# Two-layer vision transformer tower with two mixture-of-experts feed-forward blocks

A Trainium2 kernel in raw Bass, and a series of changes to it. Each change is traced through the code, then its result is given.

The kernel runs 512 tokens of 64 features as four chunks of 128 in two halves, each engine following its own program. PE writes matmul and transpose results to the eight PSUM banks, addressed by `bank(h, i)` or by number in `ps`; ACT and DVE evacuate them, DVE computes the norm statistics, and Pool raises the variances to the power -0.5 and prepares constants and weight remainders. Named semaphores order one engine against another: each producer raises its counter on the instruction that completes a piece, and the consumer waits for a count. The first expert block loops over `HC` = 11 column blocks through a ring of `RING` = 5 slots. Its weights and activations are split into a copy and a remainder, so that `split`, `split_down`, `hgh` and `hgl` order ACT, Pool and PE.

## The inputs

The reference program's inputs, by name, type and shape:

~~~text
x: float32 [8, 3, 128, 128]
L0_tok_conv_w: float32 [64, 3, 16, 16]
L0_tok_conv_b: float32 [64]
L0_tok_ln_w: float32 [64]
L0_tok_ln_b: float32 [64]
L0_tok_qkv_w: float32 [192, 64]
L0_tok_qkv_b: float32 [192]
L0_tok_proj_w: float32 [64, 64]
L0_tok_proj_b: float32 [64]
L0_tok_ff_w1: float32 [256, 64]
L0_tok_ff_b1: float32 [256]
L0_tok_ff_w2: float32 [64, 256]
L0_tok_ff_b2: float32 [64]
L0_attn_Wq: float32 [64, 64]
L0_attn_bq: float32 [64]
L0_attn_Wk: float32 [64, 64]
L0_attn_bk: float32 [64]
L0_attn_Wv: float32 [64, 64]
L0_attn_bv: float32 [64]
L0_ffn_ln1_w: float32 [64]
L0_ffn_ln2_w: float32 [64]
L0_ffn_wq: float32 [64, 64]
L0_ffn_wk: float32 [32, 64]
L0_ffn_wv: float32 [32, 64]
L0_ffn_wo: float32 [64, 64]
L0_ffn_router_w: float32 [8, 64]
L0_ffn_w1: float32 [8, 170, 64]
L0_ffn_w2: float32 [8, 64, 170]
L0_ffn_w3: float32 [8, 170, 64]
L1_attn_Wqkv: float32 [192, 64]
L1_attn_ln1_g: float32 [64]
L1_attn_ln1_b: float32 [64]
L1_attn_W1: float32 [64, 64]
L1_attn_b1: float32 [64]
L1_attn_W2: float32 [64, 64]
L1_attn_b2: float32 [64]
L1_attn_ln2_g: float32 [64]
L1_attn_ln2_b: float32 [64]
L1_ffn_gate_w: float32 [64, 8]
L1_ffn_gate_b: float32 [8]
L1_ffn_w1: float32 [8, 64, 256]
L1_ffn_b1: float32 [8, 256]
L1_ffn_w2: float32 [8, 256, 64]
L1_ffn_b2: float32 [8, 64]
~~~

## The kernel

This version passes the check below. Parts that the changes do not touch are left out, as marked.

~~~python
from contextlib import ExitStack
import numpy as np
import concourse.bass as bass
from concourse import mybir
F32 = mybir.dt.float32
F32R = mybir.dt.float32r
BF16 = mybir.dt.bfloat16
U32 = mybir.dt.uint32
ALU = mybir.AluOpType
ACT = mybir.ActivationFunctionType
AX_X = mybir.AxisListType.X
P = 128
B, D, N = 8, 64, 64
T = B * N
NC = T // P
KC = 3 * 16 * 16 // P
HF = 256
NE = 8
HID = int(8 / 3 * D)
HC = -(-NE * HID // P)
HALF = T // 2
CAP = -(-5 * T // (4 * NE))
NEG = -1e30
COMB_DVE = (1, 2, 3, 4, 5, 7)
NORMS = ["emb", "pre_attn", "pre_ffn", "rms", "pre_l1", "l1a", "l1b", "pre_moe"]
KEEP_CLOCK = {
    ("in_conv", 0): (24, 1),
}
RING = 5
LEAD = 3
LAG = 3
PAT_PARTS = [slice(0, 2), slice(2, 4), slice(4, KC)]
FLOAT_MAX = float(np.finfo(np.float32).max)
INF_TO = 1e4
def layout(parts):
    at, n = {}, 0
    for name, width in parts:
        at[name] = (n, n + width)
        n += width
    return at, n
ROWS, ROWS_N = layout([("ln_w", D), ("ln_b", D), ("pe", D), ("ff_b2", D), ("ln1_g", D), ("ln1_b", D),
                       ("ln2_g", D), ("ln2_b", D)])
COLS, COLS_N = layout([("conv_b", 1), ("ff_b2", 1), ("ln1_w", 1), ("ln2_w", 1), ("moe_b1", 2 * NE)])
# ... lines 44 to 47 left out
CON, CON_N = layout([("ident", P), ("mask8", 8), ("vmask8", D), ("mask4", 4), ("vmask4", D), ("cos", N),
                     ("sin", N), ("causal", N), ("pair", P), ("bm", 72), ("iota8", NE), ("slots", CAP),
                     ("slotid", 1), ("expert", NE)])
def vit_tower(nc: bass.Bass, pat, wconv, rows, cols, w65, w64, ff2, f13, fw2, m1, m2, mb2, con, sel, tri, out):
    with ExitStack() as ctx:
        def sb(name, shape, dt=F32):
            return ctx.enter_context(nc.sbuf_tensor(name, shape, dt))
        def sem(name):
            return ctx.enter_context(nc.semaphore(name))
        ps = ctx.enter_context(nc.psum_tensor("ps", [P, 8, 512], F32))
# ... lines 58 to 68 left out
        def row(name):
            return rows_s[:, ROWS[name][0]:ROWS[name][1]]
        def col(name, n=P):
            return cols_s[0:n, COLS[name][0]:COLS[name][1]]
        def w5(name):
            return w65_s[:, W65[name][0]:W65[name][1]]
        def w4(name):
            return w64_s[:, W64[name][0]:W64[name][1]]
        def con_(name, n=P):
            return con_s[0:n, CON[name][0]:CON[name][1]]
# ... lines 79 to 87 left out
        def stats_tiles(name):
            return sb(name + "_st", [P, NC, 6]), sb(name + "_mv", [P, NC, 2]), sb(name + "_ve", [P, NC, 2]), \
                sb(name + "_rs", [P, NC, 2])
# ... lines 91 to 149 left out
        with ExitStack() as first_stages:
            def early(name, shape, dt=F32):
                return first_stages.enter_context(nc.sbuf_tensor(name, shape, dt))
# ... lines 153 to 202 left out
        with ExitStack() as first_experts:
            def moe(name, shape, dt=F32):
                return first_experts.enter_context(nc.sbuf_tensor(name, shape, dt))
# ... lines 206 to 213 left out
        hid = sb("hid", [P, NE, 2, CAP])
        ybf = sb("ybf", [CAP, NE, D])
        ybs = sb("ybs", [CAP, NE, 2, D], F32R)
        ylow = sb("ylow", [P, NC, D])
        y7 = sb("y7", [P, NC, D])
        finite = sb("finite", [P, NC, D], U32)
        above = sb("above", [P, NC, D])
        below = sb("below", [P, NC, D])
        ynum = sb("ynum", [P, NC, D])
        h6 = sb("h6", [P, NC, D])
        in_conv, in_pat, in_small, in_w, in_big = sem("in_conv"), [sem("in_pat%d" % n) for n in range(len(PAT_PARTS))], \
            sem("in_small"), sem("in_w"), sem("in_big")
        out_stored = sem("out_stored")
        dve_step, act_step, pool_step = sem("dve_step"), sem("act_step"), sem("pool_step")
        S = {}
        for name in """split_down k8_copy q8_copy pT8_act flT hid_dve combT_pool prob ylow idle late_setup hgh hgl setup mconst conv_ps conv_f conv_t h0 h0_ps h0T ff1a_ps g0
            ff2a_ps fT qk8_ps v8_ps k8 k8x v8 s8_ps s8 p8 pT8_ps pT8 o8_ps o8 o8T_ps o8T proj_ps h1 h1T_ps
            h1T ff1b_ps g1 ff2b_ps h2 n2 n2T_ps n2T aqk_ps av_ps aqk av sa_ps sa pa paT_ps paT oa_ps h3 r3
            r3T_ps r3T q4_ps k4_ps v4_ps q4bd k4x v4 s4_ps s4 p4 pT4_ps pT4 o4_ps o4 o4T_ps o4T wo_ps x4 fl
            flT_ps fs rt_ps lse lexp gpart gT_ps gT split a_ps b_ps gc_ps asil sb hgb moe_ps moeT moeTb_ps h4
            x5 x5T_ps x5T lq_ps lkv_ps eq ek phq phk kv_ps kv t5_ps y5 x1 x1T_ps x1T l1h_ps g5 l1y_ps y6 x7
            x7T_ps x7T g_ps lse1 lex1 oh1b cum_ps disp bufT_ps bufT code cod_ps codb combT hid_ps hid y_ps
            ybs comb_ps h6 variance rstd""".split():
            S[name] = sem(name)
        block = ctx.enter_context(nc.Block())
        def norm_count(name, h):
            return 2 * NORMS.index(name) + h + 1
        def half(h):
            return slice(h * HALF, (h + 1) * HALF)
        def chunks(h):
            return slice(2 * h, 2 * h + 2)
        def tok(c):
            return slice(c * P, (c + 1) * P)
        def bank(h, i):
            return ps[:, 4 * h + i, :]
        @block.sync
        def _(sp):
# ... lines 251 to 259 left out
            sp.dma_start(f13_s[:], f13).then_inc(in_big, 16)
            sp.dma_start(m1_s[:], m1).then_inc(in_big, 16)
            sp.dma_start(fw2_s[:], fw2).then_inc(in_big, 16)
            sp.dma_start(sel_f[:], sel).then_inc(in_big, 16)
            sp.dma_start(m2_s[:], m2).then_inc(in_big, 16)
# ... lines 265 to 272 left out
        def _(pool):
            pool.memset(mhalf[:], -0.5).then_inc(S["mconst"], 1)
            pool.memset(q_bd[:], 0.0)
            pool.memset(q4_bd[:], 0.0).then_inc(S["setup"], 1)
            def rsqrt(name, n):
                for h in range(2):
                    pool.wait_ge(S["variance"], norm_count(name, h))
                    ve, rs = ln[name][2], ln[name][3]
                    pool.tensor_tensor(rs[:, chunks(h), 0:n], ve[:, chunks(h), 0:n],
                                       mhalf[:, 0:2 * n].rearrange("p (c n) -> p c n", n=n),
                                       ALU.pow).then_inc(S["rstd"], 1)
            pool.wait_ge(S["mconst"], 1)
            rsqrt("emb", 1)
            pool.wait_ge(in_big, 16 * 7)
            pool.tensor_copy(sel_s[:], sel_f[:])
            pool.tensor_copy(tri_s[:], tri_f[:]).then_inc(S["split"], 1)
            pool.wait_ge(S["split"], 2)
            for j in range(2):
                pool.tensor_tensor(f13l[:, j], f13_s[:, j], f13h[:, j], ALU.subtract)
            pool.wait_ge(S["split_down"], 1)
            pool.tensor_tensor(fw2s[:, :, 1], fw2_s[:], fw2s[:, :, 0], ALU.subtract)
            pool.tensor_tensor(m1l[:], m1_s[:], m1h[:], ALU.subtract).then_inc(S["split"], 1)
            rsqrt("pre_attn", 1)
            rsqrt("pre_ffn", 2)
            rsqrt("rms", 1)
            pool.memset(v1[:], 0.0).then_inc(S["late_setup"], 1)
            for n, tile in enumerate((x1T, g5, x7T)):
                pool.wait_ge(S["late_setup"], n + 1)
                pool.memset(tile[D:D + 1, :], 1.0).then_inc(S["late_setup"], 1)
            pool.wait_ge(S["late_setup"], 4)
            for i in range(HC):
                pool.wait_ge(S["hgh"], i + 1)
                if i >= RING:
                    pool.wait_ge(S["moe_ps"], i - RING + 1)
                pool.tensor_tensor(hgs[:, i % RING, 1], hgb[:, i % RING], hgs[:, i % RING, 0],
                                   ALU.subtract).then_inc(S["hgl"], 1)
            rsqrt("pre_l1", 1)
            rsqrt("l1a", 1)
            rsqrt("l1b", 1)
            rsqrt("pre_moe", 1)
            pool.wait_ge(S["codb"], 1)
            for e in range(NE):
                if e not in COMB_DVE:
                    pool.tensor_scalar(combT[:, e], codb[:], con_("slotid", CAP), float(128 * e), ALU.subtract,
                                       ALU.is_equal).then_inc(S["combT_pool"], 1)
        @block.vector
        def _(dve):
            steps = [0]
            def link(ins):
                steps[0] += 1
                ins.then_inc(dve_step, 1)
                dve.wait_ge(dve_step, steps[0])
            def stats(name, src, h, eps):
                st, mv_, ve, _ = ln[name]
                for c in range(2 * h, 2 * h + 2):
                    last = dve.bn_stats(st[:, c, :], src[:, c - 2 * h, :])
                link(last)
                for c in range(2 * h, 2 * h + 2):
                    last = dve.bn_aggr(mv_[:, c, :], st[:, c, :])
                link(last)
                dve.tensor_scalar(ve[:, chunks(h), 0:1], mv_[:, chunks(h), 1:2], eps, None,
                                  ALU.add).then_inc(S["variance"], 1)
            def mean(name, c):
                return ln[name][1][:, c, 0:1]
            def rstd(name, c, i=0):
                return ln[name][3][:, c, i:i + 1]
            dve.memset(spare[:], 0.0)
            dve.memset(idle[:], 0.0).then_inc(S["idle"], 1)
            for tile in (h0T, fT, o8T):
                dve.memset(tile[D:D + 1, :], 1.0)
            dve.memset(v8[:, :, :, 16:18], 0.0)
            link(dve.memset(v4[:, :, :, 32:34], 0.0))
            for i in range(2):
                dve.memset(v8[i * N:(i + 1) * N, :, :, 16 + i:17 + i], 1.0)
                last = dve.memset(v4[i * N:(i + 1) * N, :, :, 32 + i:33 + i], 1.0)
            last.then_inc(S["setup"], 1)
            dve.wait_ge(in_small, 32)
            link(dve.tensor_tensor(lnb_pe[:], row("ln_b"), row("pe"), ALU.add))
            for h in range(2):
                dve.wait_ge(S["conv_t"], h + 1)
                stats("emb", bank(h, 1)[:, 0:P].rearrange("p (c d) -> p c d", c=2), h, 1e-5)
            for h in range(2):
# ... lines 355 to 360 left out
                for c in range(2 * h, 2 * h + 2):
                    last = dve.scalar_tensor_tensor(h0[:, c, :], yn[:, c, :], rstd("emb", c), lnb_pe[:], ALU.mult,
                                                    ALU.add)
                last.then_inc(S["h0"], 1)
            dve.wait_ge(S["setup"], 2)
            for h in range(2):
                dve.wait_ge(S["k8_copy"], h + 1)
                dve.tensor_tensor(k8x[:, chunks(h)],
                                  k8[:, chunks(h), :].unsqueeze(2).to_broadcast([P, 2, 8, N]),
# ... lines 370 to 376 left out
            for c in range(NC):
# ... lines 378 to 381 left out
                dve.tensor_tensor(s8[:, c], src, mx8[:, c, :].unsqueeze(2).to_broadcast([P, 8, N]),
                                  ALU.subtract).then_inc(S["s8"], 1)
            for c in range(0, NC, 2):
                dve.wait_ge(S["pT8_ps"], c + 1)
# ... lines 386 to 394 left out
            for h in range(2):
                dve.wait_ge(S["proj_ps"], h + 1)
                dve.tensor_tensor(h1[:, chunks(h)], bank(h, 1)[:, 0:P].rearrange("p (c d) -> p c d", c=2),
                                  h0[:, chunks(h)], ALU.add).then_inc(S["h1"], 1)
            for h in range(2):
                dve.wait_ge(S["h1"], h + 1)
# ... lines 401 to 489 left out
            for c in range(NC):
# ... lines 491 to 494 left out
                dve.tensor_tensor(s4[:, c], s4[:, c], mx4[:, c, :].unsqueeze(2).to_broadcast([P, 4, N]),
                                  ALU.subtract).then_inc(S["s4"], 1)
            for c in range(NC):
                dve.wait_ge(S["o4_ps"], 2 * (c // 2) + 2)
# ... lines 499 to 524 left out
            for h in range(2):
                dve.wait_ge(S["flT_ps"], h + 1)
                dve.tensor_scalar(flT[:, half(h)], bank(h, 0)[:, 0:HALF], col("ln2_w"), None, ALU.mult).then_inc(
                    S["flT"], 1)
            for h in range(2):
                dve.wait_ge(S["flT"], h + 1)
                link(dve.tensor_copy(fs[:, half(h)], flT[:, half(h)]))
                dve.tensor_tensor(fs[D:P, half(h)], flT[D:P, half(h)], fs[D:P, half(h)],
                                  ALU.subtract).then_inc(S["fs"], 1)
            dve.wait_ge(S["rt_ps"], 1)
            src = ps[:, 1, 0:NC * NE].rearrange("p (c e) -> p c e", c=NC)
            for c in range(NC):
                last = dve.max(top8[:, c, :], src[:, c, :])
            link(last)
            dve.tensor_tensor(lse[:], src, top8[:, :, 0:1].to_broadcast([P, NC, 8]), ALU.subtract).then_inc(S["lse"], 1)
            for c in range(NC):
                last = dve.max_index(topi[:, c, :], top8[:, c, :], src[:, c, :])
# ... lines 542 to 554 left out
            link(dve.tensor_copy(gpart[:, :, 0], gat[:]))
            dve.tensor_tensor(gpart[:, :, 1], gat[:], gpart[:, :, 0], ALU.subtract).then_inc(S["gpart"], 1)
            def product(i):
                dve.wait_ge(S["asil"], i + 1)
                dve.wait_ge(S["b_ps"], i + 1)
                if i >= RING:
                    dve.wait_ge(S["hgl"], i - RING + 1)
                dve.tensor_tensor(hgb[:, i % RING], asil[:, i % 2], ps[:, (3, 7)[i % 2], :],
                                  ALU.mult).then_inc(S["sb"], 1)
            for i in range(LEAD):
                product(i)
            for i in range(HC):
                dve.wait_ge(S["sb"], i + 1)
                dve.wait_ge(S["gc_ps"], i + 1)
                dve.tensor_tensor(hgb[:, i % RING], hgb[:, i % RING], ps[:, (1, 5)[i % 2], :],
                                  ALU.mult).then_inc(S["hgb"], 1)
                if i + LEAD < HC:
                    product(i + LEAD)
            for h in range(2):
                link(dve.tensor_tensor(hx[:, chunks(h)], h3[:, chunks(h)], x4[:, chunks(h)], ALU.add))
            for h in range(2):
                dve.wait_ge(S["moeTb_ps"], h + 1)
                src = bank(h, 1)[:, 0:2 * P].rearrange("p (c w d) -> p c w d", c=2, w=2)
                link(dve.tensor_tensor(h4a[:, chunks(h)], src[:, :, 0, :], hx[:, chunks(h)], ALU.add))
                link(dve.tensor_tensor(h4[:, chunks(h)], src[:, :, 1, :], h4a[:, chunks(h)], ALU.add))
                stats("pre_l1", h4[:, chunks(h)], h, 1e-5)
            for h in range(2):
                dve.wait_ge(S["rstd"], norm_count("pre_l1", h))
                for c in range(2 * h, 2 * h + 2):
                    last = dve.tensor_scalar(x5[:, c], h4[:, c], mean("pre_l1", c), rstd("pre_l1", c),
                                             ALU.subtract, ALU.mult)
                last.then_inc(S["x5"], 1)
            dve.wait_ge(S["late_setup"], 1)
            for i in range(2):
                last = dve.memset(v1[i * N:(i + 1) * N, :, i, D:72], 1.0)
            link(last)
            for h in range(2):
                dve.wait_ge(S["lkv_ps"], h + 1)
                src = bank(h, 1)[:, 0:256].rearrange("p (c w d) -> p c w d", c=2, w=2)
                dve.wait_ge(S["ek"], h + 1)
                for i in range(2):
                    rr = slice(i * N, (i + 1) * N)
                    dve.tensor_copy(v1[rr, chunks(h), i, 0:D], src[rr, :, 1, :])
                dve.scalar_tensor_tensor(phk[:, chunks(h)], ek[:, chunks(h)], 1.0, rk[:, chunks(h)], ALU.min,
                                         ALU.add).then_inc(S["phk"], 1)
# ... lines 600 to 635 left out
            for h in range(2):
                cs = chunks(h)
                dve.wait_ge(S["rstd"], norm_count("l1b", h))
                for c in range(2 * h, 2 * h + 2):
                    last = dve.scalar_tensor_tensor(yn6[:, c], y6[:, c], mean("l1b", c), row("ln2_g"),
                                                    ALU.subtract, ALU.mult)
                link(last)
                for c in range(2 * h, 2 * h + 2):
                    last = dve.scalar_tensor_tensor(h5[:, c], yn6[:, c], rstd("l1b", c), h4b[:, c], ALU.mult,
                                                    ALU.add)
                link(last)
                stats("pre_moe", h5[:, cs], h, 1e-5)
            for h in range(2):
                cs = chunks(h)
                dve.wait_ge(S["rstd"], norm_count("pre_moe", h))
                for c in range(2 * h, 2 * h + 2):
                    last = dve.tensor_scalar(x7[:, c], h5[:, c], mean("pre_moe", c), rstd("pre_moe", c),
                                             ALU.subtract, ALU.mult)
                last.then_inc(S["x7"], 1)
                dve.wait_ge(S["x7"], h + 1)
                link(dve.tensor_copy(x7s[:, cs, 0], x7[:, cs]))
                link(dve.tensor_tensor(x7s[:, cs, 1], x7[:, cs], x7s[:, cs, 0], ALU.subtract))
            for h in range(2):
                cs = chunks(h)
                dve.wait_ge(S["g_ps"], h + 1)
                src = bank(h, 0)[:, 0:16].rearrange("p (c e) -> p c e", c=2)
                for c in range(2):
                    last = dve.max(top1[:, 2 * h + c, :], src[:, c, :])
                link(last)
                dve.tensor_tensor(lse1[:, cs], src, top1[:, cs, 0:1].to_broadcast([P, 2, 8]),
                                  ALU.subtract).then_inc(S["lse1"], 1)
                for c in range(2):
                    last = dve.max_index(toi1[:, 2 * h + c, :], top1[:, 2 * h + c, :], src[:, c, :])
                link(last)
                link(dve.tensor_copy(tof1[:, cs], toi1[:, cs]))
                iota = con_("iota8").unsqueeze(1).to_broadcast([P, 2, 8])
                link(dve.tensor_tensor(oh1[:, cs], iota, tof1[:, cs, 0:1].to_broadcast([P, 2, 8]), ALU.is_equal))
                dve.tensor_copy(oh1b[:, cs], oh1[:, cs]).then_inc(S["oh1b"], 1)
            for h in range(2):
                cs = chunks(h)
                dve.wait_ge(S["cum_ps"], h + 1)
                link(dve.tensor_tensor(posn[:, cs], bank(h, 1)[:, 0:16].rearrange("p (c e) -> p c e", c=2),
# ... lines 678 to 688 left out
            link(dve.tensor_reduce(lsu1[:], lex1[:], AX_X, ALU.add))
            dve.reciprocal(prob[:], lsu1[:]).then_inc(S["prob"], 1)
            dve.wait_ge(S["cod_ps"], 1)
            dve.tensor_copy(codb[:], ps[0:CAP, 3, :]).then_inc(S["codb"], 1)
            dve.wait_ge(S["codb"], 1)
            def slot_columns(eng, e):
                return eng.tensor_scalar(combT[:, e], codb[:], con_("slotid", CAP), float(128 * e), ALU.subtract,
                                         ALU.is_equal)
            def hidden(e):
                dve.wait_ge(S["hid_ps"], e + 1)
                k = COLS["moe_b1"][0] + 2 * e + 1
                dve.tensor_scalar(hid[:, e, 1], ps[:, (2, 6)[e % 2], 0:CAP], cols_s[:, k:k + 1], 0.0, ALU.add,
                                  ALU.max).then_inc(S["hid_dve"], 1)
            for e in range(NE):
                hidden(e)
                if e in COMB_DVE:
                    slot_columns(dve, e).then_inc(S["combT"], 1)
            for i in range(2):
# ... lines 707 to 710 left out
                link(dve.tensor_copy(ybs[:, es, 0], ybf[:, es]))
                dve.tensor_tensor(ybs[:, es, 1], ybf[:, es], ybs[:, es, 0], ALU.subtract).then_inc(S["ybs"], 1)
            for h in range(2):
                cs = chunks(h)
                dve.wait_ge(S["ylow"], h + 1)
                for c in range(2):
                    last = dve.scalar_tensor_tensor(y7[:, 2 * h + c], ps[:, (1, 7)[h], c * P:c * P + D],
# ... lines 718 to 724 left out
                link(dve.copy_predicated(ynum[:, cs], finite[:, cs], y7[:, cs]))
                dve.tensor_tensor(h6[:, cs], ynum[:, cs], h5[:, cs], ALU.add).then_inc(S["h6"], 1)
        @block.scalar
        def _(act):
            def evac(dst, src, ready, n, done, bias=None):
                act.wait_ge(S[ready], n)
                if bias is None:
                    act.activation(dst, src, ACT.Copy).then_inc(S[done], 1)
                else:
                    act.activation(dst, src, ACT.Identity, bias=bias).then_inc(S[done], 1)
            def load_table(func):
                act.activation(spare[:, 1:2], spare[:, 0:1], func).then_inc(act_step, 1)
                loads[0] += 1
                act.wait_ge(act_step, loads[0])
            loads = [0]
            act.wait_ge(S["idle"], 1)
            load_table(ACT.Gelu_apprx_tanh)
            act.wait_ge(in_conv, 32)
# ... lines 743 to 746 left out
            for h in range(2):
                act.wait_ge(S["ff1a_ps"], h + 1)
                act.activation(g0[:, :, half(h)], bank(h, 3).rearrange("p (j t) -> p j t", j=2),
                               ACT.Gelu_apprx_tanh).then_inc(S["g0"], 1)
            load_table(ACT.Exp)
            for h in range(2):
                evac(fT[0:D, half(h)], bank(h, 0)[0:D, 0:HALF], "ff2a_ps", h + 1, "fT", col("ff_b2", D))
            act.wait_ge(S["setup"], 2)
            for h in range(2):
                act.wait_ge(S["qk8_ps"], h + 1)
                pq = bank(h, 1).rearrange("p (w c i t) -> p w c i t", w=2, c=2, i=2)
                for w, dst in ((1, lambda rr, i: k8[rr, chunks(h), :]),
                               (0, lambda rr, i: q_bd[rr, chunks(h), i * N:(i + 1) * N])):
                    for i in range(2):
                        rr = slice(i * D, (i + 1) * D)
                        last = act.activation(dst(rr, i), pq[rr, w, :, i, :], ACT.Copy)
                    last.then_inc(S["k8_copy" if w else "q8_copy"], 1)
            act.wait_ge(in_big, 16 * 7)
            for j in range(2):
                last = act.activation(f13h[:, j], f13_s[:, j], ACT.Copy)
            last.then_inc(S["split"], 1)
            for c in range(NC):
                act.wait_ge(S["s8"], c + 1)
                act.activation(s8[:, c], s8[:, c], ACT.Exp).then_inc(S["p8"], 1)
            for c in range(1, NC, 2):
                evac(pT8[:, c], bank(c // 2, 2).rearrange("p (g t) -> p g t", g=4), "pT8_ps", c + 1, "pT8_act")
            act.activation(fw2s[:, :, 0], fw2_s[:], ACT.Copy)
            act.activation(m1h[:], m1_s[:], ACT.Copy).then_inc(S["split_down"], 1)
            load_table(ACT.Gelu_apprx_tanh)
            for h in range(2):
                evac(o8T[0:D, half(h)], bank(h, 0)[0:D, 0:HALF], "o8T_ps", h + 1, "o8T")
            for h in range(2):
                evac(h0T[0:D, half(h)], bank(h, 2)[0:D, 0:HALF], "h1T_ps", h + 1, "h1T")
            for h in range(2):
                act.wait_ge(S["ff1b_ps"], h + 1)
                act.activation(g0[:, :, half(h)], bank(h, 3).rearrange("p (j t) -> p j t", j=2),
                               ACT.Gelu_apprx_tanh).then_inc(S["g1"], 1)
            load_table(ACT.Exp)
            for h in range(2):
                evac(fT[0:D, half(h)], bank(h, 1)[0:D, 0:HALF], "n2T_ps", h + 1, "n2T")
            for h in range(2):
                evac(aqk[:, :, half(h)], bank(h, 2)[0:D, :].rearrange("p (w t) -> p w t", w=2), "aqk_ps", h + 1, "aqk")
            for h in range(2):
# ... lines 790 to 807 left out
            def silu(i):
                act.wait_ge(S["a_ps"], i + 1)
                if i >= 2:
                    act.wait_ge(S["sb"], i - 1)
                act.activation(asil[:, i % 2], ps[:, (0, 4)[i % 2], :], ACT.Silu).then_inc(S["asil"], 1)
            def first_part(i):
                act.wait_ge(S["hgb"], i + 1)
                if i >= RING:
                    act.wait_ge(S["moe_ps"], i - RING + 1)
                act.activation(hgs[:, i % RING, 0], hgb[:, i % RING], ACT.Copy).then_inc(S["hgh"], 1)
            silu(0)
            silu(1)
# ... lines 820 to 829 left out
            for h in range(2):
                act.activation(moeT[:, half(h)], ps[:, 6, half(h)], ACT.Copy).then_inc(S["moeT"], 1)
            for h in range(2):
                evac(x5T[:, half(h)], bank(h, 3)[0:D, 0:HALF], "x5T_ps", h + 1, "x5T")
# ... lines 834 to 844 left out
            for h in range(2):
                act.wait_ge(S["l1h_ps"], h + 1)
                act.activation(g5[0:D, half(h)], bank(h, 1)[0:D, 0:HALF], ACT.Gelu).then_inc(S["g5"], 1)
            load_table(ACT.Exp)
            for h in range(2):
# ... lines 850 to 853 left out
            for i in range(2):
                act.wait_ge(S["bufT_ps"], i + 1)
                act.activation(bufT[:, 4 * i:4 * i + 4], ps[:, (2, 6)[i], 0:4 * CAP].rearrange("p (e s) -> p e s", e=4),
                               ACT.Copy).then_inc(S["bufT"], 1)
            for e in range(NE):
                act.wait_ge(S["hid_ps"], e + 1)
                k = COLS["moe_b1"][0] + 2 * e
                act.activation(hid[:, e, 0], ps[:, (0, 4)[e % 2], 0:CAP], ACT.Relu,
                               bias=cols_s[:, k:k + 1]).then_inc(S["hid"], 1)
            act.wait_ge(S["prob"], 1)
            for h in range(2):
                act.wait_ge(S["comb_ps"], h + 1)
                for c in range(2):
                    last = act.activation(ylow[:, 2 * h + c], ps[:, (1, 7)[h], c * P + D:(c + 1) * P], ACT.Copy,
                                          scale=prob[:, 2 * h + c:2 * h + c + 1])
                last.then_inc(S["ylow"], 1)
        @block.tensor
        def _(pe):
            def flip(dst, src, n=P):
                return pe.transpose(dst, src, con_s[0:n, 0:n])
            def keep_clock(awaited, i):
                n, b = KEEP_CLOCK.get((awaited, i), (0, 0))
                for _ in range(n):
                    pe.matmul(ps[:, b, 0:HALF], idle[:, 0:P], idle[:, 0:HALF], start=True, stop=True)
            pe.wait_ge(S["idle"], 1)
            keep_clock("in_conv", 0)
            pe.wait_ge(in_conv, 32)
            for n, at in enumerate(PAT_PARTS):
                pe.wait_ge(in_pat[n], 16)
                for h in range(2):
# ... lines 884 to 886 left out
                    if at.stop == KC:
                        last.then_inc(S["conv_ps"], 1)
            keep_clock("in_small", 0)
            pe.wait_ge(in_small, 32)
            for h in range(2):
                keep_clock("conv_f", h)
                pe.wait_ge(S["conv_f"], h + 1)
                for c in range(2):
                    last = flip(bank(h, 1)[:, c * D:(c + 1) * D], conv_f[:, tok(2 * h + c)], D)
                last.then_inc(S["conv_t"], 1)
            def rows_to_features(h, b, src, ready, done, need=None):
                keep_clock(ready, h)
                pe.wait_ge(S[ready], need if need else h + 1)
                for c in range(2):
                    last = flip(bank(h, b)[0:D, tok(c)], src[:, 2 * h + c, :])
                last.then_inc(S[done], 1)
# ... lines 903 to 905 left out
            pe.wait_ge(in_w, 48)
            pe.wait_ge(S["setup"], 2)
            def ff1(h, src, ready, done):
                keep_clock(ready, h)
                pe.wait_ge(S[ready], h + 1)
                for j in range(2):
                    last = pe.matmul(bank(h, 3)[:, j * HALF:(j + 1) * HALF], w5("ff1")[:, j * P:(j + 1) * P],
                                     src[:, half(h)], start=True, stop=True)
                last.then_inc(S[done], 1)
            for h in range(2):
                ff1(h, h0T, "h0T", "ff1a_ps")
            for h in range(2):
                keep_clock("g0", h)
                pe.wait_ge(S["g0"], h + 1)
                for j in range(2):
                    last = pe.matmul(bank(h, 0)[0:D, 0:HALF], ff2_s[:, j, :], g0[:, j, half(h)],
# ... lines 922 to 935 left out
            for c in range(NC):
                keep_clock("k8x", c)
                pe.wait_ge(S["k8x"], c // 2 + 1)
                pe.wait_ge(S["q8_copy"], c // 2 + 1)
                pe.matmul(bank(c // 2, (3, 0)[c % 2]), q_bd[:, c, :], k8x[:, c].rearrange("p g k -> p (g k)"),
                          start=True, stop=True).then_inc(S["s8_ps"], 1)
# ... lines 942 to 951 left out
            for c in range(NC):
                keep_clock("pT8", c)
                pe.wait_ge(S["pT8_act"] if c % 2 else S["pT8"], c // 2 + 1)
                pe.wait_ge(S["v8"], c // 2 + 1)
                pe.wait_ge(S["s8"], min(NC, 2 * (c // 2) + 2))
# ... lines 957 to 1062 left out
                                     start=True, stop=True)
                last.then_inc(S["wo_ps"], 1)
            for h in range(2):
                keep_clock("fl", h)
                pe.wait_ge(S["fl"], h + 1)
                for c in range(2):
                    last = flip(bank(h, 0)[:, tok(c)], fl[:, 2 * h + c].rearrange("p w d -> p (w d)"))
                last.then_inc(S["flT_ps"], 1)
            keep_clock("fs", 0)
            pe.wait_ge(S["flT"], 2)
            for c in range(NC):
                last = pe.matmul(ps[:, 1, c * NE:(c + 1) * NE], flT[0:D, tok(c)], w4("router"), start=True, stop=True)
            last.then_inc(S["rt_ps"], 1)
            pe.wait_ge(S["fs"], 2)
            keep_clock("split", 0)
            pe.wait_ge(S["split"], 3)
            def up(i):
                if i >= 2:
                    pe.wait_ge(S["asil"], i - 1)
                    pe.wait_ge(S["sb"], i - 1)
                for j, b, done in ((0, (0, 4)[i % 2], "a_ps"), (1, (3, 7)[i % 2], "b_ps")):
                    pe.matmul(ps[:, b, :], f13h[:, j, i * P:(i + 1) * P], fs[:], start=True, stop=False)
                    pe.matmul(ps[:, b, :], f13l[:, j, i * P:(i + 1) * P], fs[:], start=False,
                              stop=True).then_inc(S[done], 1)
            def gates(i):
                if i >= 2:
                    pe.wait_ge(S["hgb"], i - 1)
                pe.matmul(ps[:, (1, 5)[i % 2], :], sel_s[:, i * P:(i + 1) * P], gT[:], start=True,
                          stop=True).then_inc(S["gc_ps"], 1)
            up(0)
            up(1)
# ... lines 1094 to 1102 left out
            def down(i):
                pe.wait_ge(S["hgl"], i + 1)
                both = fw2s[:, i].rearrange("p w d -> p (w d)")
                pe.matmul(ps[:, 6, :], both, hgs[:, i % RING, 0], start=(i == 0), stop=False)
                pe.matmul(ps[:, 6, :], both, hgs[:, i % RING, 1], start=False,
                          stop=(i == HC - 1)).then_inc(S["moe_ps"], 1)
# ... lines 1109 to 1150 left out
            keep_clock("late_setup", 0)
            pe.wait_ge(S["late_setup"], 4)
            for h in range(2):
                rows_to_features(h, 0, x1, "x1", "x1T_ps")
            for h in range(2):
                keep_clock("x1T", h)
                pe.wait_ge(S["x1T"], h + 1)
                pe.matmul(bank(h, 1)[0:D, 0:HALF], w5("l1w1"), x1T[:, half(h)], start=True,
                          stop=True).then_inc(S["l1h_ps"], 1)
            for h in range(2):
                keep_clock("g5", h)
                pe.wait_ge(S["g5"], h + 1)
                for c in range(2):
                    last = pe.matmul(bank(h, 2)[:, c * D:(c + 1) * D], g5[:, tok(2 * h + c)], w5("l1w2"),
# ... lines 1165 to 1168 left out
            for h in range(2):
                keep_clock("x7T", h)
                pe.wait_ge(S["x7T"], h + 1)
                for c in range(2):
                    last = pe.matmul(bank(h, 0)[:, c * NE:(c + 1) * NE], x7T[:, tok(2 * h + c)], w5("gate"),
# ... lines 1174 to 1199 left out
            def outputs(e):
                pe.wait_ge(S["hid"], e + 1)
                pe.wait_ge(S["hid_dve"], e + 1)
                for j in range(2):
                    last = pe.matmul(ps[0:CAP, (5, 3)[e // 4], (e % 4) * D:(e % 4 + 1) * D], hid[:, e, j],
                                     m2_s[:, e, j, :], start=(j == 0), stop=(j == 1))
                if e % 4 == 3:
                    last.then_inc(S["y_ps"], 1)
            for e in range(NE):
                keep_clock("bufT", e)
                pe.wait_ge(S["bufT"], 2 if e else 1)
                if e >= 2:
                    keep_clock("hid", e)
                    pe.wait_ge(S["hid"], e - 1)
                    pe.wait_ge(S["hid_dve"], e - 1)
                for j in range(2):
                    dst = ps[:, ((0, 4), (2, 6))[j][e % 2], 0:CAP]
# ... lines 1217 to 1224 left out
            pe.wait_ge(S["combT"], len(COMB_DVE))
            pe.wait_ge(S["combT_pool"], NE - len(COMB_DVE))
            pe.wait_ge(S["ybs"], 2)
            for h in range(2):
# ... lines 1229 to 1233 left out
def constants():
    f = np.float32
    con = np.zeros((P, CON_N), f)
    def put(name, a):
        a = np.asarray(a, f)
        con[:a.shape[0], CON[name][0]:CON[name][1]] = a
# ... lines 1240 to 1258 left out
    put("iota8", np.tile(np.arange(NE), (P, 1)))
    put("slots", np.tile(np.arange(1, CAP + 1), (P, 1)))
    put("slotid", np.arange(1, P + 1)[:, None])
    put("expert", np.tile(128 * np.arange(NE) + 0, (P, 1)))
    expert = np.minimum(np.arange(HC * P) // HID, NE - 1)
    sel = np.tile(expert[None] == np.arange(NE)[:, None], (2, 1)).astype(f)
# ... lines 1265 to 1269 left out
    return con, sel, tri, np.tile(pe, (2, 1))
def kernel(**inputs):
# ... lines 1272 to 1278 left out
    def bcast(v):
        return np.broadcast_to(v[None], (P, D))
# ... lines 1281 to 1283 left out
    cols = np.concatenate([np.tile(a["L0_tok_conv_b"], 2)[:, None], np.tile(a["L0_tok_ff_b2"], 2)[:, None],
                           np.tile(a["L0_ffn_ln1_w"], 2)[:, None], np.tile(a["L0_ffn_ln2_w"], 2)[:, None],
                           a["L1_ffn_b1"].reshape(NE * 2, P).T], 1)
    def with_bias(w, b):
        return np.concatenate([w, b[None]], 0)
# ... lines 1289 to 1308 left out
    def stacked(w):
        w = np.pad(w.reshape(NE * HID, D).T, ((0, 0), (0, pad)))
        return np.concatenate([w, w], 0)
# ... lines 1312 to 1314 left out
    m1 = np.tile(a["L1_ffn_w1"].transpose(1, 0, 2), (2, 1, 1))
# ... lines 1316 to 1321 left out
    for name, v in sent.items():
        v = np.ascontiguousarray(v)
        arrays[f"in_{name}"] = v
        args[name] = nc.dram_tensor(f"in_{name}", v.shape, mybir.dt.from_np(v.dtype), kind="ExternalInput").ap()
    args["out"] = nc.dram_tensor("out_0", (T, D), F32, kind="ExternalOutput").ap()
# ... lines 1327 to 1330 left out
~~~

## The check

Each version is built for the chip and then run in the instruction-level simulator with its race detector on. The run must end, and the outputs must be finite and agree with the reference within bounds. A version can fail by a data race (a PSUM bank conflict among them), a semaphore race, a deadlock, NaN or inf, wrong values, a read of memory that it has not written, or a refusal by the build. The simulator fills memory that was never written with NaN and refuses most reads of bytes that still belong to an earlier tile.

## Change 1, to the kernel above

~~~diff
--- before.py
+++ after.py
@@ -574,9 +574,8 @@
                 link(dve.tensor_tensor(hx[:, chunks(h)], h3[:, chunks(h)], x4[:, chunks(h)], ALU.add))
             for h in range(2):
                 dve.wait_ge(S["moeTb_ps"], h + 1)
-                src = bank(h, 1)[:, 0:2 * P].rearrange("p (c w d) -> p c w d", c=2, w=2)
-                link(dve.tensor_tensor(h4a[:, chunks(h)], src[:, :, 0, :], hx[:, chunks(h)], ALU.add))
-                link(dve.tensor_tensor(h4[:, chunks(h)], src[:, :, 1, :], h4a[:, chunks(h)], ALU.add))
+                link(dve.tensor_tensor(h4[:, chunks(h)], bank(h, 1)[:, 0:P].rearrange("p (c d) -> p c d", c=2),
+                                       hx[:, chunks(h)], ALU.add))
                 stats("pre_l1", h4[:, chunks(h)], h, 1e-5)
             for h in range(2):
                 dve.wait_ge(S["rstd"], norm_count("pre_l1", h))
@@ -652,9 +651,9 @@
                     last = dve.tensor_scalar(x7[:, c], h5[:, c], mean("pre_moe", c), rstd("pre_moe", c),
                                              ALU.subtract, ALU.mult)
                 last.then_inc(S["x7"], 1)
-                dve.wait_ge(S["x7"], h + 1)
-                link(dve.tensor_copy(x7s[:, cs, 0], x7[:, cs]))
-                link(dve.tensor_tensor(x7s[:, cs, 1], x7[:, cs], x7s[:, cs, 0], ALU.subtract))
+            dve.wait_ge(S["x7"], 2)
+            link(dve.tensor_copy(x7s[:, :, 0], x7[:]))
+            link(dve.tensor_tensor(x7s[:, :, 1], x7[:], x7s[:, :, 0], ALU.subtract))
             for h in range(2):
                 cs = chunks(h)
                 dve.wait_ge(S["g_ps"], h + 1)
~~~

DVE now forms `h4` with one add of `bank(h, 1)[:, 0:P]` to `hx`, and fills `x7s` for both halves at once after `x7` reaches 2. Two things are to be checked: whether `bank(h, 1)[:, 0:P]` holds the complete MoE sums of the half's two chunks in order, and whether `x7s` is fully written before any engine reads it.

`down` multiplies by `fw2s[:, i].rearrange("p w d -> p (w d)")`, so row w·64+d of `ps[:, 6, :]` holds weight part w of feature d: part 0 from ACT's copy, part 1 from Pool's remainder. The removed read, `"p (c w d) -> p c w d"` with `c=2, w=2`, gives the layout after the transpose: chunk 2h in columns 0:128, chunk 2h+1 in columns 128:256.

The new `bank(h, 1)[:, 0:P]`, cut as `(c d)`, takes columns 0:64 for chunk 2h, which lacks its remainder part. For chunk 2h+1 it takes 64:128, the remainder part of chunk 2h's tokens. The sums of chunk 2h+1 at 128:256 are not added, so tokens 128–255 and 384–511 lose their expert term.

`x7` receives two increments from DVE's own loop, so the wait at 2 passes. Both `x7s` writes are closed by `link` ahead of DVE's wait for `g_ps`, where the per-half writes also ended; that place holds. The wrong `h4` enters `stats("pre_l1", ...)` and `x5`, and the output values are wrong.

Verdict: it gives wrong values.

Result: the version gave wrong values.

~~~text
output 0 (8, 64, 64): relative error 5.258e-01 (under 2e-2 is asked for); farthest at (6, 9, 55): 7.722992897033691 for -18.91607093811035
~~~

## Change 2, to the kernel above

This one passes the check and is taken as given; a later change starts from it.

~~~diff
--- before.py
+++ after.py
@@ -226,7 +226,7 @@
         out_stored = sem("out_stored")
         dve_step, act_step, pool_step = sem("dve_step"), sem("act_step"), sem("pool_step")
         S = {}
-        for name in """split_down k8_copy q8_copy pT8_act flT hid_dve combT_pool prob ylow idle late_setup hgh hgl setup mconst conv_ps conv_f conv_t h0 h0_ps h0T ff1a_ps g0
+        for name in """k8_copy q8_copy pT8_act flT hid_dve combT_pool prob ylow idle late_setup hgh hgl setup mconst conv_ps conv_f conv_t h0 h0_ps h0T ff1a_ps g0
             ff2a_ps fT qk8_ps v8_ps k8 k8x v8 s8_ps s8 p8 pT8_ps pT8 o8_ps o8 o8T_ps o8T proj_ps h1 h1T_ps
             h1T ff1b_ps g1 ff2b_ps h2 n2 n2T_ps n2T aqk_ps av_ps aqk av sa_ps sa pa paT_ps paT oa_ps h3 r3
             r3T_ps r3T q4_ps k4_ps v4_ps q4bd k4x v4 s4_ps s4 p4 pT4_ps pT4 o4_ps o4 o4T_ps o4T wo_ps x4 fl
@@ -286,26 +286,25 @@
             pool.wait_ge(in_big, 16 * 7)
             pool.tensor_copy(sel_s[:], sel_f[:])
             pool.tensor_copy(tri_s[:], tri_f[:]).then_inc(S["split"], 1)
-            pool.wait_ge(S["split"], 2)
+            pool.wait_ge(S["split"], 3)
             for j in range(2):
                 pool.tensor_tensor(f13l[:, j], f13_s[:, j], f13h[:, j], ALU.subtract)
-            pool.wait_ge(S["split_down"], 1)
             pool.tensor_tensor(fw2s[:, :, 1], fw2_s[:], fw2s[:, :, 0], ALU.subtract)
             pool.tensor_tensor(m1l[:], m1_s[:], m1h[:], ALU.subtract).then_inc(S["split"], 1)
             rsqrt("pre_attn", 1)
             rsqrt("pre_ffn", 2)
             rsqrt("rms", 1)
-            pool.memset(v1[:], 0.0).then_inc(S["late_setup"], 1)
-            for n, tile in enumerate((x1T, g5, x7T)):
-                pool.wait_ge(S["late_setup"], n + 1)
-                pool.memset(tile[D:D + 1, :], 1.0).then_inc(S["late_setup"], 1)
-            pool.wait_ge(S["late_setup"], 4)
             for i in range(HC):
                 pool.wait_ge(S["hgh"], i + 1)
                 if i >= RING:
                     pool.wait_ge(S["moe_ps"], i - RING + 1)
                 pool.tensor_tensor(hgs[:, i % RING, 1], hgb[:, i % RING], hgs[:, i % RING, 0],
                                    ALU.subtract).then_inc(S["hgl"], 1)
+            pool.memset(v1[:], 0.0).then_inc(S["late_setup"], 1)
+            for n, tile in enumerate((x1T, g5, x7T)):
+                pool.wait_ge(S["late_setup"], n + 1)
+                pool.memset(tile[D:D + 1, :], 1.0).then_inc(S["late_setup"], 1)
+            pool.wait_ge(S["late_setup"], 4)
             rsqrt("pre_l1", 1)
             rsqrt("l1a", 1)
             rsqrt("l1b", 1)
@@ -765,13 +764,13 @@
             for j in range(2):
                 last = act.activation(f13h[:, j], f13_s[:, j], ACT.Copy)
             last.then_inc(S["split"], 1)
+            act.activation(fw2s[:, :, 0], fw2_s[:], ACT.Copy)
+            act.activation(m1h[:], m1_s[:], ACT.Copy).then_inc(S["split"], 1)
             for c in range(NC):
                 act.wait_ge(S["s8"], c + 1)
                 act.activation(s8[:, c], s8[:, c], ACT.Exp).then_inc(S["p8"], 1)
             for c in range(1, NC, 2):
                 evac(pT8[:, c], bank(c // 2, 2).rearrange("p (g t) -> p g t", g=4), "pT8_ps", c + 1, "pT8_act")
-            act.activation(fw2s[:, :, 0], fw2_s[:], ACT.Copy)
-            act.activation(m1h[:], m1_s[:], ACT.Copy).then_inc(S["split_down"], 1)
             load_table(ACT.Gelu_apprx_tanh)
             for h in range(2):
                 evac(o8T[0:D, half(h)], bank(h, 0)[0:D, 0:HALF], "o8T_ps", h + 1, "o8T")
~~~

## Change 3, on top of change 2

~~~diff
--- before.py
+++ after.py
@@ -1074,7 +1074,7 @@
             last.then_inc(S["rt_ps"], 1)
             pe.wait_ge(S["fs"], 2)
             keep_clock("split", 0)
-            pe.wait_ge(S["split"], 3)
+            pe.wait_ge(S["split"], 4)
             def up(i):
                 if i >= 2:
                     pe.wait_ge(S["asil"], i - 1)
~~~

PE now waits for `split` at 4 instead of 3 before its first call of `up`. Two things are to be checked: whether Pool's wait for `split` at 3 guarantees that `f13h`, `fw2s[:, :, 0]` and `m1h` are written, and whether the fourth increment of `split` always arrives, and only after Pool has written `f13l`.

In the version it starts from, ACT raises `split` on the last `f13h` copy and again on the `m1h` copy, with `fw2s[:, :, 0]` between them in one strict FIFO queue. Pool raises it on `tri_s`, and on `m1l` behind its wait. Only three increments exist ahead of `pool.wait_ge(S["split"], 3)`, so the wait needs both of ACT's. `f13h`, `fw2s[:, :, 0]` and `m1h` are written when Pool subtracts.

Pool's `tri_s` needs `variance` for `emb`, raised after `conv_t`, which is early PE work. ACT's two increments stand ahead of its `pT8_act` increments, which PE awaits before it comes to `split`. Pool then reaches `m1l` with no further wait, so the fourth increment needs nothing behind PE's wait.

That increment is on `m1l`, issued after both `f13l` subtracts. The Trainium skill, "GPSIMD Engine Reference", states that a core starts its next instruction when its share of the last is finished and that completion takes all eight cores. Count 4, which needs all four increments, therefore finds `f13l` written.

Verdict: it passes the check.

Result: the version passed the check.

## Change 4, to the kernel above

~~~diff
--- before.py
+++ after.py
@@ -295,17 +295,17 @@
             rsqrt("pre_attn", 1)
             rsqrt("pre_ffn", 2)
             rsqrt("rms", 1)
-            pool.memset(v1[:], 0.0).then_inc(S["late_setup"], 1)
-            for n, tile in enumerate((x1T, g5, x7T)):
-                pool.wait_ge(S["late_setup"], n + 1)
-                pool.memset(tile[D:D + 1, :], 1.0).then_inc(S["late_setup"], 1)
-            pool.wait_ge(S["late_setup"], 4)
             for i in range(HC):
                 pool.wait_ge(S["hgh"], i + 1)
                 if i >= RING:
                     pool.wait_ge(S["moe_ps"], i - RING + 1)
                 pool.tensor_tensor(hgs[:, i % RING, 1], hgb[:, i % RING], hgs[:, i % RING, 0],
                                    ALU.subtract).then_inc(S["hgl"], 1)
+            pool.memset(v1[:], 0.0).then_inc(S["late_setup"], 1)
+            for n, tile in enumerate((x1T, g5, x7T)):
+                pool.wait_ge(S["late_setup"], n + 1)
+                pool.memset(tile[D:D + 1, :], 1.0).then_inc(S["late_setup"], 1)
+            pool.wait_ge(S["late_setup"], 4)
             rsqrt("pre_l1", 1)
             rsqrt("l1a", 1)
             rsqrt("l1b", 1)
@@ -1075,7 +1075,7 @@
             last.then_inc(S["rt_ps"], 1)
             pe.wait_ge(S["fs"], 2)
             keep_clock("split", 0)
-            pe.wait_ge(S["split"], 3)
+            pe.wait_ge(S["split"], 4)
             def up(i):
                 if i >= 2:
                     pe.wait_ge(S["asil"], i - 1)
~~~

Pool's memsets of `v1`, `x1T`, `g5` and `x7T` move behind the `hgl` loop, and PE waits for `split` at 4 instead of 3 before `up`. Two things are to be checked: whether nothing that feeds `hgh` or `moe_ps` waits on `late_setup`, and whether `split` receives four increments without any work that PE issues after its wait.

`hgh` is raised in `first_part`, which waits for `hgb` and `moe_ps`. `hgb` follows `sb` and `gc_ps`; `sb` follows `asil`, `b_ps` and `hgl`; `asil` follows `a_ps`; `moe_ps` is raised in `down`, which waits for `hgl`. DVE's `dve.wait_ge(S["late_setup"], 1)` stands behind its `hgb` loop, and PE's wait for `late_setup` at 4 stands behind `down`, ahead of the `x1` transposes. Moving the memsets behind the loop closes no circle of its own.

`split` is raised by Pool's `tri_s` copy, by ACT's last `f13h` copy and by Pool's `m1l` subtract. That is three, and all of them arrive without the PE work behind the wait. PE now waits for 4 ahead of `up(0)`, and a fourth increment does not come.

So `a_ps` and `b_ps` stay at 0. ACT holds in `silu(0)` and `asil` stays at 0; DVE holds in `product(0)`, so `sb` and `hgb` stay at 0; `hgh` stays at 0, and Pool parks at i = 0 on `hgh` at 1. The moved memsets behind that loop are never issued, and the run deadlocks with PE parked on `split`.

Verdict: it deadlocks.

Result: the version deadlocked.

~~~text
DeadlockException: Deadlock detected!
simulate(): machine quiescent with 38 timeline(s) still parked — deadlock:
  core 0 I-106: parked on SemWait { wait: SyncWait { sync_type: semaphore, id: 122, ant_name: Some("hgh"), wait_mode: sem_ge_imm, wait_value: Some(1), wait_reg: None }, receive_overhead_ns: 35 }
  core 0 I-108: parked on DeviceAcquire { device: Engine { engine: Pool, component: WAIT_STAGE }, role: OTHER, parts: DeviceParts { mask: 65535, mode: 0 } }
  core 0 I-110: parked on DeviceAcquire { device: Engine { engine: Pool, component: WAIT_STAGE }, role: OTHER, parts: DeviceParts { mask: 65535, mode: 0 } }
  core 0 I-112: parked on DeviceAcquire { device: Engine { engine: Pool, component: WAIT_STAGE }, role: OTHER, parts: DeviceParts { mask: 65535, mode: 0 } }
[cut]
~~~
